# A change to a kernel

A Trainium2 kernel in raw Bass. Each change is traced through the code before it is run; then its result is given, and at the end why.

## The inputs

From the reference program:

~~~python
kernel_name = 'mk_seq_preln_d2_jaxref_r8_d9a99d'
~~~

The reference program's inputs, by name, type and shape:

~~~text
L0_attn_x: float32 [4, 1024, 128]
L0_attn_Wq: float32 [128, 128]
L0_attn_Wk: float32 [128, 128]
L0_attn_Wv: float32 [128, 128]
L0_attn_Wo: float32 [128, 128]
L0_ffn_Wq: float32 [128, 512]
L0_ffn_Wk: float32 [128, 512]
L0_ffn_Wv: float32 [128, 512]
L0_ffn_Wqa: float32 [128, 64]
L0_ffn_Wqb: float32 [64, 512]
L0_ffn_Wka: float32 [128, 64]
L0_ffn_Wkb: float32 [64, 512]
L0_ffn_Wg1a: float32 [128, 16]
L0_ffn_Wg1b: float32 [16, 512]
L0_ffn_bg1: float32 [512]
L0_ffn_Wg2a: float32 [128, 16]
L0_ffn_Wg2b: float32 [16, 512]
L0_ffn_bg2: float32 [512]
L0_ffn_We: float32 [128, 4]
L0_ffn_Wga: float32 [128, 64]
L0_ffn_Wgb: float32 [64, 512]
L0_ffn_norm_w: float32 [64]
L0_ffn_Wo: float32 [512, 128]
L1_attn_Wqkv_w: float32 [128, 384]
L1_attn_Wqkv_b: float32 [384]
L1_attn_out_w: float32 [128, 128]
L1_attn_out_b: float32 [128]
L1_attn_W_static: float32 [16, 8, 8]
L1_attn_Lambda_raw: float32 [16, 8, 8]
L1_attn_Gamma: float32 [16, 8, 8]
L1_attn_gate_w1: float32 [128, 64]
L1_attn_gate_b1: float32 [64]
L1_attn_gate_w2: float32 [64, 16]
L1_attn_gate_b2: float32 [16]
L1_ffn_Wg: float32 [16, 128]
L1_ffn_We_gate: float32 [16, 64, 128]
L1_ffn_We_up: float32 [16, 64, 128]
L1_ffn_We_down: float32 [16, 128, 64]
L1_ffn_Ws_gate: float32 [256, 128]
L1_ffn_Ws_up: float32 [256, 128]
L1_ffn_Ws_down: float32 [128, 256]
L1_ffn_Wsg: float32 [1, 128]
~~~

## The kernel

This version passes the check below. Parts that the changes do not touch are left out, as marked.

~~~python
from contextlib import ExitStack
import numpy as np
import concourse.bass as bass
from concourse import mybir
ALU = mybir.AluOpType
ACT = mybir.ActivationFunctionType
AX = mybir.AxisListType
F32 = mybir.dt.float32
BF16 = mybir.dt.bfloat16
P = 128
BANK = 512
EPS = 1e-5
HEADS, HD = 16, 8
GROUP = 4
GROUPS = HEADS // GROUP
WINDOW = 64
GLA_HEADS, GLA_D = 8, 64
PAIRS = GLA_HEADS // 2
GLA_CHUNK = 64
ROUTES = 4
# ... lines 21 to 25 left out
SPLIT = 3
NEG_ROW = 96
TWO_ONES = 1.0 + 127 * 2.0 ** -16
ATT_SCALE = float(1.0 / np.sqrt(HD))
class Signal:
    def __init__(self, sem, known):
        self.sem, self.known, self.count, self.at = sem, known, 0, {}
    def up(self, event, by=1):
        self.count += by
        self.at[event] = self.count
        return self.sem
# ... lines 37 to 41 left out
    def wait_ge(self, signal, event):
        value = signal.value(event)
        if value > self.passed.get(signal, 0):
            self.passed[signal] = value
            self.e.wait_ge(signal.sem, value)
def constant_columns():
# ... lines 48 to 50 left out
    mid = (r < GLA_CHUNK) * np.ones((1, 1))
# ... lines 52 to 85 left out
def window_order(batches, NT):
    units = [(b, g) for b in range(batches) for g in range(GROUPS)]
    maxima = [[("M", b, g, n) for n in range(NT)] for b, g in units]
    prepare = lambda b: [("norm", b)] + [("turn", b, h) for h in range(2)] + [("q", b), ("k", b)]
# ... lines 90 to 100 left out
    order = prepare(0) + [("L", 0, g) for g in range(GROUPS)] + opened(0) + maxima[0] + [("S", *units[0])]
    ahead = []
    for u in range(1, len(units)):
        rows = list(maxima[u])
# ... lines 105 to 110 left out
    for b, g in units:
        side = []
        if g == 0 and b:
            order += opened(b)
            side = finish(b - 1)
        if g == 1 and b + 1 < batches:
            side = prepare(b + 1)
# ... lines 118 to 133 left out
def build(nc, x_in, packed, x_out, place, batches, T, known):
    sizes = {k: a.shape[1] for k, a in packed.items()}
    NT = T // P
    HALVES = T // BANK
# ... lines 138 to 140 left out
    with ctx:
        def sb(name, shape, dt=F32):
            return ctx.enter_context(nc.sbuf_tensor(name, shape, dt))
        def signal(name):
            signals[name] = Signal(ctx.enter_context(nc.semaphore(name)), known and known[name])
            return signals[name]
        pe, dv, ac, gp, sp = (Queue(e) for e in (nc.tensor, nc.vector, nc.scalar, nc.gpsimd, nc.sync))
# ... lines 148 to 163 left out
        def w(name, a=0, b=None):
            layer, first, rows, cols = place[name]
            t = low_rank if layer == "l" else regions[REGION_OF[layer]]
            return t[0:rows, first + a:first + (cols if b is None else b)]
# ... lines 168 to 180 left out
        scratch = {s: nc.dram_tensor(f"scratch_{s}", (batches, SPLIT, P, T), BF16, kind="Internal").ap() for s in "qk"}
        whole = {s: nc.dram_tensor(f"whole_{s}", (batches, P, T), F32, kind="Internal").ap() for s in "qk"}
# ... lines 183 to 195 left out
        def act_constants(staged):
# ... lines 197 to 200 left out
            for n in BF_CONSTANTS:
                first = place[n][1]
# ... lines 203 to 211 left out
        xn_made, xn_turned, xnT_made = signal("xn_made"), signal("xn_turned"), signal("xnT_made")
# ... lines 213 to 241 left out
        def dve_norm_tiles(s, b, h):
            dv.wait_ge(norm_step, (s, b, 3))
            for n in range(4 * h, 4 * h + 4):
                if len(xn_order) >= 4:
                    dv.wait_ge(xn_turned, xn_order[-4])
                xn_order.append((s, b, n))
                nc.vector.tensor_scalar(xn[n % 4][:, :], x[:, b * NT + n, :], moments[:, n, 0:1], rstd[:, 3, n:n + 1],
                                        ALU.subtract, ALU.mult).then_inc(xn_made.up((s, b, n)), 1)
        def pool_norm_tiles(s, b, h):
            gp.wait_ge(norm_step, (s, b, 3))
            for n in range(4 * h, 4 * h + 4):
                if len(xn_order) >= 4:
                    gp.wait_ge(xn_turned, xn_order[-4])
                xn_order.append((s, b, n))
                nc.gpsimd.tensor_scalar(xn[n % 4][:, :], x[:, b * NT + n, :], moments[:, n, 0:1], rstd[:, 3, n:n + 1],
                                        ALU.subtract, ALU.mult).then_inc(xn_made.up((s, b, n)), 1)
# ... lines 258 to 271 left out
        rest = carve([P, T])
        parts = carve([P, SPLIT, T], BF16)
# ... lines 274 to 296 left out
        def window():
# ... lines 298 to 509 left out
            def act_program():
                left = None
                for item in order:
# ... lines 513 to 521 left out
                    elif kind in ("q", "k"):
                        b = item[1]
                        before = ("q", b) if kind == "k" else ("k", b - 1)
# ... lines 525 to 580 left out
            def sp_program():
                for item in order:
                    kind = item[0]
                    if kind in ("q", "k"):
                        b = item[1]
                        sp.wait_ge(split_step, (kind, b, "mid"))
                        sp.wait_ge(split_low, (kind, b, "low"))
                        nc.sync.dma_start(scratch[kind][b].rearrange("a p t -> p a t"), parts[:, :, :]).then_inc(
                            scratch_there[kind].up(b, 16), 16)
                    elif kind == "L":
                        _, b, g = item
                        heads = slice(g * GROUP, (g + 1) * GROUP)
                        sp.wait_ge(cleared, g)
                        if b:
                            sp.wait_ge(key_scored, last_scored(b - 1, g))
                        for side in "qk":
                            sp.wait_ge(scratch_there[side], b)
                            for row in range(SPLIT * SPLIT):
                                part = row // SPLIT if side == "q" else row % SPLIT
                                rows = scratch[side][b, part, g * GROUP * HD:(g + 1) * GROUP * HD, :]
                                nc.sync.dma_start(stacks[side][row * HD:(row + 1) * HD, heads, :],
                                                  rows.rearrange("(h d) t -> d h t", d=HD)).then_inc(
                                    stack_there[g].up(b, 16), 16)
                    elif kind == "S":
                        _, b, g = item
                        sp.wait_ge(neg_T_made, (b, g))
                        if b:
                            sp.wait_ge(key_scored, last_scored(b - 1, g))
                        sp.wait_ge(cleared, g)
                        for a in range(SPLIT):
                            nc.sync.dma_start(q_stack[NEG_ROW + a:NEG_ROW + a + 1, g * GROUP:(g + 1) * GROUP, :],
                                              neg_T[a * GROUP:(a + 1) * GROUP, :]).then_inc(
                                shift_there[g % 2].up((b, g), 16), 16)
            def pool_program():
                words = lambda ap: ap.rearrange("p h t -> p (h t)").bitcast(F32)
                for g in range(GROUPS):
# ... lines 617 to 623 left out
                    if g == 0:
                        nc.gpsimd.memset(v_nat[:, :, :, :], 0.0).then_inc(cleared.up("v_zero"), 1)
                        gp.wait_ge(cleared, "v_zero")
                        nc.gpsimd.memset(v_nat[:, :, :, HD:HD + 1], 1.0).then_inc(cleared.up("v"), 1)
# ... lines 628 to 634 left out
        PARTS = ((0, 0), (0, 1), (1, 0), (1, 1), (0, 2), (2, 0))
        SCORE = len(PARTS) * HD
        SHIFT = SCORE + SPLIT
        cq_stack = [carve([P, HEADS // 2, T], BF16) for i in range(2)]
        ck_stack = [carve([P, HEADS // 2, T], BF16) for i in range(2)]
        c_stacks = {"q": cq_stack, "k": ck_stack}
        c_full, c_vT, c_rest = carve([P, T]), carve([P, T]), carve([P, T])
        c_parts = carve([P, SPLIT, T], BF16)
        c_values = [carve([P, NT, HEADS, HD + 1]) for i in range(2)]
        c_max = carve([P, NT, 2, HEADS])
        c_neg = carve([P, NT, SPLIT * GROUP], BF16)
        c_neg_rest = carve([P, NT, GROUP])
        c_neg_T = [carve([SPLIT * GROUP, T], BF16) for i in range(2)]
        c_probs = [carve([P, 2 * BANK]) for i in range(4)]
        c_o_T = carve([P, GROUPS, T])
        c_att = [carve([P, 2, P]) for i in range(2)]
        c_attT = [carve([P, 2 * P]) for i in range(2)]
        c_share = [carve([P, 2, HEADS]) for i in range(2)]
        c_spread = {s: [carve([P, T]) for i in range(2)] for s in "kq"}
        c_y = carve([P, T])
        c_y_gated = c_rest
        c_beta_T = carve([P, T])
        c_hidden_T = c_beta_T[0:P // 2, :]
        c_alpha = [carve([P, NT, HEADS]) for i in range(2)]
        c_beta = c_rest[:, :].rearrange("p (n d) -> p n d", d=P)
        c_retain = carve([P, HD])
        c_bk = carve([P, 1])
# ... lines 662 to 667 stand in the diff
        c_shift_there = [signal(f"c_shift_there_{i}") for i in range(2)]
        c_valued, c_values_made, c_vT_made = signal("c_valued"), signal("c_values_made"), signal("c_vT_made")
        c_row_scored, c_max_taken, c_max_joined = signal("c_row_scored"), signal("c_max_taken"), signal("c_max_joined")
# ... lines 671 to 674 left out
        c_added, c_bias_added = signal("c_added"), signal("c_bias_added")
        c_gate_mm, c_gate_act, c_gate_step = signal("c_gate_mm"), signal("c_gate_act"), signal("c_gate_step")
        c_spread_there = {(s, i): signal(f"c_spread_there_{s}{i}") for s in "kq" for i in range(2)}
        c_kv_made, c_state_made, c_state_scaled = signal("c_kv_made"), signal("c_state_made"), signal("c_state_scaled")
        c_y_step, c_y_summed, c_y_gate = signal("c_y_step"), signal("c_y_summed"), signal("c_y_gate")
        c_beta_made = signal("c_beta_made")
        KEY_STEPS = [(c, j) for c in range(HALVES) for j in range((c + 1) * BANK // P)]
# ... lines 682 to 693 stand in the diff
                if u > 1:
                    rows.insert(2, ("S", *units[u - 1]))
                ahead += rows
            ahead.append(("S", *units[-1]))
# ... lines 698 to 723 stand in the diff
                        done += 1
                        while taken < len(ahead) and taken < (done + lead) * ratio:
                            order.append(ahead[taken])
                            taken += 1
                    if late:
                        order.append(late)
# ... lines 730 to 736 stand in the diff
            s = "c"
            order = causal_order()
            on_ring = ("turn", "q", "k", "gate1", "gate2", "beta", "vT", "v", "M", "S", "W", "att", "tp")
# ... lines 740 to 744 left out
            w_index = {item: i for i, item in enumerate(w_items)}
            chunk = lambda b, g, c: (b * GROUPS + g) * HALVES + c
            first_query = lambda c, j: max(c * BANK, j * P)
            last_W = lambda b, g: ("W", b, g, *KEY_STEPS[-1], 1)
# ... lines 749 to 754 stand in the diff
                    pe.wait_ge(xnT_made, (s, b, item[2]))
                elif kind in ("q", "k"):
                    pe.wait_ge(c_split, (kind, b, "high"))
                elif kind == "gate1":
                    pe.wait_ge(c_gate_act, (b, "gelu"))
                elif kind == "gate2":
                    pe.wait_ge(c_gate_step, (b, "bias"))
                elif kind == "beta":
                    pe.wait_ge(c_gate_act, (b, "beta"))
                elif kind == "vT":
# ... lines 765 to 769 left out
                elif kind == "S":
# ... lines 771 to 780 left out
            def pe_program():
# ... lines 782 to 784 left out
                for item in order:
# ... lines 786 to 819 left out
                    elif kind == "vT":
# ... lines 821 to 823 left out
                            mm = nc.tensor.matmul(ps[:, h * BANK:(h + 1) * BANK], w("c_wv"),
                                                  xnT_0[:, h * BANK:(h + 1) * BANK], start=True, stop=True)
                        mm.then_inc(c_projected.up(("vT", b)), 1)
# ... lines 827 to 832 left out
                    elif kind == "M":
                        _, b, g, n, k = item
                        pe.wait_ge(c_stack_there[b % 2], b)
# ... lines 836 to 879 left out
                    elif kind == "V":
# ... lines 881 to 886 left out
                        pe.wait_ge(c_cleared, ("ones", 1))
# ... lines 888 to 890 left out
                        for i in range(2):
                            weights = c_probs[w_index["W", b, g, c, j, i] % 4]
                            for r in range(2):
# ... lines 894 to 900 stand in the diff
                    elif kind == "att":
                        _, b, p = item
                        for n in (2 * p, 2 * p + 1):
                            for g in range(GROUPS):
# ... lines 905 to 908 left out
                    elif kind == "tp":
# ... lines 910 to 915 left out
                        if p:
                            pe.wait_ge(c_attT_made, (b, p - 1))
                            pe.wait_ge(c_y_gate, b)
                            for n in range(2):
                                t = 2 * (p - 1) + n
# ... lines 921 to 927 stand in the diff
                    nc.vector.memset(acc[i][:, :], 0.0).then_inc(c_sums_cleared.up("all"), 1)
                dv.wait_ge(weights_in[s], "all")
                dv.wait_ge(c_constant, "retain")
# ... lines 931 to 935 left out
                for item in order:
                    kind = item[0]
                    ps = slot.get(item)
                    if kind == "norm":
# ... lines 940 to 945 stand in the diff
                        dv.wait_ge(c_gate_mm, (b, 2))
                        if b >= 2:
                            dv.wait_ge(c_att_step, (b - 2, pairs - 1, "share"))
                        nc.vector.tensor_tensor(alpha[:, :, :], ps[:, 0:NT * HEADS].rearrange("p (n h) -> p n h", h=HEADS),
                                                w("c_gb2_row").unsqueeze(1).to_broadcast([P, NT, HEADS]), ALU.add).then_inc(
                            c_gate_step.up((b, "bias")), 1)
# ... lines 952 to 956 left out
                    elif kind == "vT":
                        b = item[1]
                        dv.wait_ge(c_projected, ("vT", b))
                        if b:
                            dv.wait_ge(c_kv_made, (b - 1, HD - 1))
                        nc.vector.tensor_scalar(c_vT[:, :], ps[:, :], w("c_bv"), None, ALU.add).then_inc(c_vT_made.up(b), 1)
                    elif kind == "v":
                        _, b, h = item
                        dv.wait_ge(c_valued, (b, h))
                        if b >= 2:
                            dv.wait_ge(c_weighed, ("V", b - 2, GROUPS - 1, *KEY_STEPS[-1]))
                        nc.vector.tensor_tensor(
                            c_values[b % 2][:, 4 * h:4 * h + 4, :, 0:HD],
                            ps[:, 0:BANK].rearrange("p (n h d) -> p n h d", n=4, d=HD),
                            w("c_bv_row").rearrange("p (h d) -> p h d", d=HD).unsqueeze(1).to_broadcast([P, 4, HEADS, HD]),
                            ALU.add).then_inc(c_values_made.up((b, h)), 1)
                    elif kind == "M":
                        _, b, g, n, k = item
                        part, a, c, h0, per = causal_pieces(n)[k]
                        width = c - a
                        src = ps[:, :].rearrange("p (r c) -> p r c", r=2)[:, :, 0:per * width]
                        dst = c_max[:, n, part, g * GROUP + h0:g * GROUP + h0 + 2 * per]
# ... lines 979 to 985 left out
                        if n == NT - 1 and k == len(causal_pieces(n)) - 1:
                            dv.wait_ge(c_max_taken, item)
                            late = c_max[:, NT // 2:NT, :, g * GROUP:(g + 1) * GROUP]
                            nc.vector.tensor_tensor(late[:, :, 0, :], late[:, :, 0, :], late[:, :, 1, :], ALU.min).then_inc(
                                c_max_joined.up((b, g)), 1)
                    elif kind == "scan":
                        _, b, j = item
                        sk = c_spread["k"][j % 2]
                        dv.wait_ge(c_kv_made, (b, j))
                        nc.vector.tensor_tensor_scan(sk[:, :], c_retain[:, j:j + 1].to_broadcast([P, T]), sk[:, :], 0.0,
                                                     ALU.mult, ALU.add).then_inc(c_state_made.up((b, j)), 1)
                    elif kind == "att":
                        _, b, p = item
                        view = ps[:, :].rearrange("p (n h c) -> p n h c", n=2, c=32)
                        share, at = c_share[p % 2], c_att[p % 2]
# ... lines 1001 to 1007 stand in the diff
                            dv.wait_ge(c_att_turned, (b, p - 2))
                        elif b:
                            dv.wait_ge(c_att_turned, (b - 1, pairs - 2 + p))
                        nc.vector.tensor_tensor(
                            at[:, :, :].rearrange("p n (h d) -> p n h d", d=HD), view[:, :, :, 0:HD],
                            share[:, :, :].unsqueeze(3).to_broadcast([P, 2, HEADS, HD]), ALU.mult).then_inc(
                            c_att_step.up((b, p, "scaled")), 1)
                    elif kind == "tp" and item[2]:
# ... lines 1016 to 1018 left out
                        dv.wait_ge(c_bias_added, b)
                        nc.vector.tensor_tensor(tiles, tiles, ps[:, BANK:BANK + 2 * P], ALU.add).then_inc(
                            c_added.up((b, p - 1)), 1)
            def act_program():
                nc.scalar.preload_act_table_set("natural_log_exp_and_others")
                ac.wait_ge(weights_in[s], "all")
                nc.scalar.activation(c_retain[:, :], w("c_lambda"), ACT.Exp).then_inc(c_constant.up("retain"), 1)
                nc.scalar.activation(c_bk[:, :], w("c_bk"), ACT.Copy, scale=ATT_SCALE).then_inc(c_constant.up("bk"), 1)
                ac.wait_ge(c_constant, "bk")
                for item in order:
                    kind = item[0]
                    ps = slot.get(item)
                    if kind == "norm":
                        act_norm(s, item[1])
                    elif kind == "turn":
                        _, b, h = item
                        if b:
                            ac.wait_ge(c_projected, ("vT", b - 1))
# ... lines 1037 to 1039 left out
                    elif kind in ("q", "k"):
                        b = item[1]
                        scale, bias = (ATT_SCALE, c_bk[:, :]) if kind == "k" else (1.0, w("c_bq"))
                        before = ("q", b) if kind == "k" else ("k", b - 1)
# ... lines 1044 to 1057 stand in the diff
                        b = item[1]
                        ac.wait_ge(c_gate_mm, (b, 1))
                        if b:
                            ac.wait_ge(c_gate_mm, (b - 1, 2))
                        if b >= 2:
                            ac.wait_ge(c_y_gate, b - 2)
                        nc.scalar.activation(c_hidden_T, ps[0:P // 2, :], ACT.Gelu, bias=w("c_gb1")).then_inc(
                            c_gate_act.up((b, "gelu")), 1)
                    elif kind == "gate2":
                        b = item[1]
                        nc.scalar.preload_act_table_set("natural_log_exp_and_others")
                        ac.wait_ge(c_gate_step, (b, "bias"))
                        nc.scalar.activation(c_alpha[b % 2][:, :, :], c_alpha[b % 2][:, :, :], ACT.Exp, scale=-1.0).then_inc(
                            c_gate_act.up((b, "exp")), 1)
                    elif kind == "beta":
                        b = item[1]
                        ac.wait_ge(c_gate_mm, (b, 3))
                        ac.wait_ge(c_gate_mm, (min(b + 1, batches - 1), 2))
                        nc.scalar.activation(c_beta_T[:, :], ps[:, :], ACT.Copy).then_inc(c_gate_act.up((b, "beta")), 1)
                    elif kind == "S":
# ... lines 1078 to 1080 left out
                        if u >= 2:
                            ac.wait_ge(c_shift_there[u % 2], ((u - 2) // GROUPS, (u - 2) % GROUPS))
                        nc.scalar.activation(c_neg_T[u % 2][:, :], ps[0:SPLIT * GROUP, :], ACT.Copy).then_inc(
# ... lines 1084 to 1100 left out
                    elif kind == "scale":
                        _, b, j = item
                        sk = c_spread["k"][j % 2]
                        ac.wait_ge(c_state_made, (b, j))
                        nc.scalar.activation(sk[:, :], sk[:, :], ACT.Identity, bias=w("c_static", j, j + 1),
                                             scale=w("c_gamma", j, j + 1)).then_inc(c_state_scaled.up((b, j)), 1)
                    elif kind == "tp" and item[2] < pairs:
# ... lines 1108 to 1110 left out
                            ac.wait_ge(c_mixed, (b, p - 2))
                        elif b:
                            ac.wait_ge(c_mixed, (b - 1, pairs - 2 + p))
                        nc.scalar.activation(c_attT[p % 2][:, :], ps[:, 0:2 * P], ACT.Copy).then_inc(
# ... lines 1115 to 1127 stand in the diff
                    if kind in ("q", "k"):
                        b = item[1]
# ... lines 1130 to 1151 stand in the diff
                        sp.wait_ge(c_neg_T_made, (b, g))
                        for r in range(2):
                            for p in range(2):
                                first = (2 * r + p) * SPLIT
                                nc.sync.dma_start(cq_stack[b % 2][64 * r + SCORE:64 * r + SHIFT, 2 * g + p, :],
                                                  c_neg_T[u % 2][first:first + SPLIT, :]).then_inc(
                                    c_shift_there[u % 2].up((b, g), 16), 16)
                    elif kind == "vT":
                        sp_fetch(item[1], 0)
                    elif kind == "kv" and item[2] + 1 < HD:
# ... lines 1162 to 1192 stand in the diff
                            c_split_pool.up((kind, b, "rest")), 1)
                        gp.wait_ge(c_split, (kind, b, "mid"))
                        gp.wait_ge(c_split_pool, (kind, b, "rest"))
                        nc.gpsimd.tensor_tensor(c_parts[:, 2, :], c_rest[:, :], c_parts[:, 1, :], ALU.subtract).then_inc(
                            c_split_pool.up((kind, b, "low")), 1)
                    elif kind == "M":
# ... lines 1199 to 1202 left out
                        view = heads(c_max[:, :, 0, g * GROUP:(g + 1) * GROUP])
                        left = heads(c_neg_rest[:, :, :])
                        part = lambda a: c_neg[:, :, :].rearrange("p n (r q a) -> p n r q a", r=2, a=SPLIT)[:, :, :, :, a]
# ... lines 1206 to 1208 left out
                        if u:
                            gp.wait_ge(c_neg_turned, ((u - 1) // GROUPS, (u - 1) % GROUPS))
                        nc.gpsimd.tensor_copy(part(0), view).then_inc(step(0), 1)
                        gp.wait_ge(c_neg_step, (b, g, 0))
                        nc.gpsimd.tensor_tensor(left, view, part(0), ALU.subtract).then_inc(step(1), 1)
                        gp.wait_ge(c_neg_step, (b, g, 1))
                        nc.gpsimd.tensor_copy(part(1), left).then_inc(step(2), 1)
                        gp.wait_ge(c_neg_step, (b, g, 2))
                        nc.gpsimd.tensor_tensor(part(2), left, part(1), ALU.subtract).then_inc(step(3), 1)
                        gp.wait_ge(c_neg_step, (b, g, 3))
                    elif kind == "kv":
# ... lines 1220 to 1222 left out
                        gp.wait_ge(c_spread_there["k", j % 2], (b, j))
                        nc.gpsimd.tensor_tensor(sk[:, :], sk[:, :], c_vT[:, :], ALU.mult).then_inc(c_kv_made.up((b, j)), 1)
                    elif kind == "read":
# ... lines 1226 to 1228 left out
                        gp.wait_ge(c_spread_there["q", j % 2], (b, j))
# ... lines 1230 to 1240 left out
                    elif kind == "less":
# ... lines 1242 to 1245 left out
                        if b + 1 < batches:
                            gp.wait_ge(c_split, ("k", b + 1, "mid"))
                            gp.wait_ge(c_split_pool, ("k", b + 1, "low"))
# ... lines 1249 to 1251 left out
                    elif kind == "gated":
                        b = item[1]
                        gp.wait_ge(c_gate_act, (b, "beta"))
                        gp.wait_ge(c_y_summed, (b, HD - 1))
                        nc.gpsimd.tensor_tensor(c_y_gated[:, :], c_y[:, :], c_beta_T[:, :], ALU.mult).then_inc(
# ... lines 1257 to 1263 left out
        def dve_softmax(key, src, dst, small, n):
# ... lines 1265 to 1268 left out
            nc.vector.tensor_tensor(dst, src, bc(small[:, 0, :]), ALU.subtract).then_inc(step("less"), 1)
# ... lines 1270 to 1276 left out
        def act_softmax_exp(key, dst):
            ac.wait_ge(route_step, (key, "less"))
# ... lines 1279 to 1296 left out
                nc.vector.tensor_copy(o, tmp_bf).then_inc(route_step.up((key, "part", a)), 1)
# ... lines 1298 to 1319 left out
        two = lambda shape: [carve(shape) for i in range(2)]
        gk, el, up, dn = two([P, BANK]), two([P, BANK]), two([P, BANK]), two([P, BANK])
# ... lines 1322 to 1354 left out
        def gla_order():
# ... lines 1356 to 1370 left out
            for b in range(batches):
                first, last = b * NT, (b + 1) * NT - 1
# ... lines 1373 to 1383 left out
        def gla():
# ... lines 1385 to 1599 left out
            def dve_program():
                for item in order:
# ... lines 1602 to 1661 left out
                        nc.vector.tensor_tensor(kn, proj, over_head(km[:, 0, :]), ALU.subtract).then_inc(step("less"), 1)
# ... lines 1663 to 1695 left out
                    elif kind == "mid":
                        dv.wait_ge(sum_exp, (t, 1, "decay"))
                        before = last_factor(t - 1)
# ... lines 1699 to 1740 left out
            def act_program():
                for item in order:
# ... lines 1743 to 1757 left out
                    elif kind == "rows_hot":
# ... lines 1759 to 1762 left out
                        rows = SPLIT * ROUTES
# ... lines 1764 to 1766 left out
                    elif kind == "rows_w":
                        ac.wait_ge(rows_turned, (kind, t))
                        rows = SPLIT * ROUTES
# ... lines 1770 to 1800 left out
                    elif kind == "sum":
# ... lines 1802 to 1812 left out
                        d, first = (1, 0) if i == 0 else (ROUTES, 1)
# ... lines 1814 to 1818 left out
                    elif kind == "k2t":
                        ac.wait_ge(gla_cleared, "pads")
                        for i, q in ((0, q1[t % 2]), (1, q2[t % 2])):
# ... lines 1822 to 1824 left out
                            for r in range(2):
                                rows = slice(r * GLA_D, (r + 1) * GLA_D)
# ... lines 1827 to 1835 left out
                    elif kind == "sc" and item[2] == 1 and t % NT:
# ... lines 1837 to 1839 left out
                        for r in range(2):
                            rows = slice(r * GLA_D, (r + 1) * GLA_D)
# ... lines 1842 to 1916 left out
        def moe_order():
            route = lambda b: [("norm", b), ("turn", b, 0), ("turn", b, 1), ("logits", b), ("second", b), ("rows", b)]
            order = route(0)
            for b in range(batches):
                side = route(b + 1) if b + 1 < batches else []
# ... lines 1922 to 1927 left out
        def moe():
# ... lines 1929 to 1936 left out
            index = {item: i for i, item in enumerate(i for i in order if i[0] == "hidden")}
            items = list(index)
# ... lines 1939 to 1949 left out
            def pe_program():
# ... lines 1951 to 1953 left out
                def down(item):
                    _, b, h, f = item
                    pe.wait_ge(hidden_step, (item, "weighed"))
                    if f == 0 and index[item]:
                        before = items[index[item] - 1]
# ... lines 1959 to 2028 left out
                nc.vector.scalar_tensor_tensor(rest_p, hot, -2.0, moe_p[:, :, :], ALU.mult, ALU.add).then_inc(step("rest"), 1)
# ... lines 2030 to 2033 left out
                nc.vector.tensor_tensor(hot, hot, moe_hot[:, 1, :, :], ALU.add).then_inc(step("both"), 1)
# ... lines 2035 to 2083 left out
            def act_program():
                for item in order:
# ... lines 2086 to 2094 left out
                    elif kind == "logits":
# ... lines 2096 to 2098 left out
                        if b:
                            ac.wait_ge(route_step, ((s, b - 1), "part", SPLIT - 1))
# ... lines 2101 to 2108 left out
                    elif kind == "hidden":
                        i = index[item]
                        ac.wait_ge(hidden_mm, (item, "gate"))
                        if i >= 2:
                            ac.wait_ge(hidden_step, (items[i - 2], "weighed"))
                        nc.scalar.activation(act[i % 2][:, :], ps[:, 0:BANK], ACT.Silu).then_inc(silu_made.up(item), 1)
            def pool_program():
                nc.gpsimd.memset(keep16[:, :, :], 1.0).then_inc(moe_cleared.up("ones"), 1)
                nc.gpsimd.memset(moe_rows[:, :, :], 0.0).then_inc(moe_cleared.up("rows"), 1)
                gp.wait_ge(moe_cleared, "ones")
                nc.gpsimd.memset(keep16[:, :, 0:1], 0.0).then_inc(moe_cleared.up("all"), 1)
            def sp_program():
                for item in items:
                    _, b, h, f = item
                    if f == MOE_TILES - 1:
                        tiles = slice(b * NT + 4 * h, b * NT + 4 * h + 4)
                        sp.wait_ge(moe_added, (b, h))
# ... lines 2126 to 2149 left out
        sp.wait_ge(stored, "all")
    return {name: dict(s.at) for name, s in signals.items()}
def pack(parts):
    place, width = {}, {}
    for name, a in parts.items():
# ... lines 2155 to 2157 left out
    out = {layer: np.zeros((P, n), np.float32) for layer, n in width.items()}
    for name, a in parts.items():
        layer, first, rows, cols = place[name]
        out[layer][:rows, first:first + cols] = a
    return out, place
def weight_columns(i):
    rows = lambda a: a.reshape(-1, P, a.shape[1]).transpose(1, 0, 2).reshape(P, -1)
    every = lambda v: np.tile(v.reshape(1, -1), (P, 1))
    col = lambda v: v.reshape(-1, 1)
# ... lines 2167 to 2172 stand in the diff
        "b_wq": i["L0_ffn_Wq"], "b_wk": i["L0_ffn_Wk"], "b_wv": i["L0_ffn_Wv"],
        "b_q2a": i["L0_ffn_Wqa"].T, "b_q2b": i["L0_ffn_Wqb"], "b_k2a": i["L0_ffn_Wka"].T, "b_k2b": i["L0_ffn_Wkb"],
        "b_g1a": i["L0_ffn_Wg1a"].T, "b_g1b": i["L0_ffn_Wg1b"], "b_g2a": i["L0_ffn_Wg2a"].T, "b_g2b": i["L0_ffn_Wg2b"],
# ... lines 2176 to 2188 stand in the diff
        "d_down": rows(down),
    }
def dram(nc, shape, packed):
    x_in = nc.dram_tensor("x_in", shape, F32, kind="ExternalInput").ap()
    w_in = {k: nc.dram_tensor(f"w_{k}", a.shape, F32, kind="ExternalInput").ap() for k, a in packed.items()}
    x_out = nc.dram_tensor("x_out", shape, F32, kind="ExternalOutput").ap()
    return x_in, w_in, x_out
def kernel(**inputs):
    import concourse.bacc as _bacc
    from concourse.bass_utils import run_bass_kernel_spmd as _run
    i = {k: np.asarray(v) for k, v in inputs.items()}
    x = np.ascontiguousarray(i["L0_attn_x"])
    packed, place = pack({**constant_columns(), **weight_columns(i)})
    B, T = x.shape[0:2]
# ... lines 2203 to 2206 left out
    r = _run(nc, [{"x_in": x, **{f"w_{k}": a for k, a in packed.items()}}], core_ids=[0])
    return r.results[0]["x_out"]
~~~

## The check

Each version is built for the chip and then run in the instruction-level simulator with its race detector on. The run must end, and the outputs must be finite and agree with the reference within bounds. A version can fail by a data race, a semaphore race, a deadlock, NaN or inf, wrong values, a read of memory that it has not written, or a refusal by the build. The simulator fills memory that was never written with NaN and refuses most reads of bytes that still belong to an earlier tile. The race detector takes semaphore waits and drains, with what follows from them, as order. Queue order serves between TensorE's matmuls and transposes, except in the row-tile case below; on another engine it does not order a compute instruction's write after an earlier compute instruction's read, whatever the distance. It also counts as data races, when nothing orders them, two engines on one PSUM bank and 32-partition quadrant, reads included; two matmuls from different row tiles of one tiling mode into one bank and quadrant; and two Pool instructions in which different Q7 cores both read or both write the same 16 partitions, the cores being counted from each operand's start partition. A wait on an engine's compute instruction covers its earlier compute instructions. Most reads of SBUF or PSUM bytes last written under another tensor's name are refused, padding included.

## Change 1, to the kernel above

~~~diff
--- before.py
+++ after.py
@@ -662,6 +662,7 @@
         c_cleared, c_sums_cleared, c_constant = signal("c_cleared"), signal("c_sums_cleared"), signal("c_constant")
         c_projected, c_full_made, c_split, c_split_pool = (signal("c_projected"), signal("c_full_made"), signal("c_split"),
                                                            signal("c_split_pool"))
+        c_split_first = signal("c_split_first")
         c_scratch_there = {s: signal(f"c_scratch_there_{s}") for s in "qk"}
         c_whole_there = {s: signal(f"c_whole_there_{s}") for s in "qk"}
         c_stack_there = [signal(f"c_stack_there_{i}") for i in range(2)]
@@ -682,12 +683,18 @@
         def causal_order():
             units = [(b, g) for b in range(batches) for g in range(GROUPS)]
             maxima = lambda u: [("M", *u, n, k) for n in range(NT) for k in range(len(causal_pieces(n)))]
-            prepare = lambda b: [[("norm", b), ("turn", b, 0)], [("turn", b, 1)], [("q", b)], [("k", b)], [("L", b)],
-                                 [("v", b, 0)], [("v", b, 1)], [("gate1", b)], [("gate2", b)]]
+            loads = lambda b, side: [[("L", b, side, i)] for i in range(len(PARTS) // 2)]
+            prepare = lambda b: ([[("norm", b)], [("turn", b, 0)], [("turn", b, 1)], [("q", b)], [("v", b, 0)]]
+                                 + [first + second for first, second in zip(
+                                     loads(b, "q") + loads(b, "k"),
+                                     [[], [("k", b)], [], [("v", b, 1)], [("gate1", b)], [("gate2", b)]])])
             pairs = NT // 2
             finish = lambda b: [[("att", b, 0)], [("att", b, 1)]] + [
                 [("tp", b, p)] + ([("att", b, p + 2)] if p + 2 < pairs else []) for p in range(pairs + 1)]
-            order = [i for step in prepare(0) for i in step] + [("vT", 0)] + maxima(units[0]) + [("S", *units[0])]
+            order = ([("norm", 0), ("turn", 0, 0), ("turn", 0, 1), ("q", 0)] + [i for step in loads(0, "q") for i in step]
+                     + [("k", 0)] + [i for step in loads(0, "k") for i in step]
+                     + [("v", 0, 0), ("v", 0, 1), ("gate1", 0), ("gate2", 0), ("vT", 0)] + maxima(units[0])
+                     + [("S", *units[0])])
             ahead = []
             for u in range(1, len(units)):
                 rows = maxima(units[u])
@@ -698,26 +705,28 @@
             lead, taken, done = 14, 0, 0
             ratio = (len(maxima(units[0])) + 1) / (2 * len(KEY_STEPS))
             late = None
-            for b, g in units:
-                side = [[] for s in KEY_STEPS]
-                if g == 0 and b:
+            side = [[] for u in units for k in KEY_STEPS]
+            for b in range(batches):
+                at = b * GROUPS * len(KEY_STEPS)
+                if b:
                     for i, items in enumerate(finish(b - 1)):
-                        side[i + 1] += items
-                if g == 1 and b + 1 < batches:
+                        side[at + 1 + i] += items
+                if b + 1 < batches:
                     for i, items in enumerate(prepare(b + 1)):
-                        side[i] += items
-                if g == GROUPS - 1:
-                    side[6].append(("less", b))
-                    side[8].append(("beta", b))
-                    side[11].append(("gated", b))
-                    if b + 1 < batches:
-                        side[9].append(("vT", b + 1))
-                for i in range(2):
-                    j, s = 2 * g + i, 5 * i
+                        side[at + 8 + i] += items
+                for j in range(HD):
+                    s = at + 6 * j - j % 2
                     side[s].append(("kv", b, j))
                     side[s + 2].append(("scan", b, j))
                     side[s + 3].append(("scale", b, j))
                     side[s + 4].append(("read", b, j))
+                end = at + (GROUPS - 1) * len(KEY_STEPS)
+                side[end + 6].append(("less", b))
+                side[end + 8].append(("beta", b))
+                side[end + 11].append(("gated", b))
+                if b + 1 < batches:
+                    side[end + 9].append(("vT", b + 1))
+            for b, g in units:
                 for k, (c, j) in enumerate(KEY_STEPS):
                     for i in range(2):
                         order.append(("W", b, g, c, j, i))
@@ -730,7 +739,7 @@
                         if late[4] == (late[3] + 1) * BANK // P - 1:
                             order.append(("A", *late[1:4]))
                     late = ("V", b, g, c, j)
-                    order += side[k]
+                    order += side[(b * GROUPS + g) * len(KEY_STEPS) + k]
             order += [late, ("A", *late[1:4])]
             return order + [i for step in finish(batches - 1) for i in step]
         def causal():
@@ -749,6 +758,7 @@
             unit = lambda b, g: b * GROUPS + g
             half = lambda r, rows: slice(64 * r, 64 * r + rows)
             pairs = NT // 2
+            split_done = lambda kind, b, part: (c_split_pool, (kind, b, part)) if b else (c_split_first, (kind, part))
             def pe_wait_free(item):
                 kind, b = item[0], item[1]
                 if kind == "turn":
@@ -894,7 +904,7 @@
                                 h = 2 * i + r
                                 mm = nc.tensor.matmul(
                                     acc[ci % 2][32 * h:32 * h + HD + 1, a - c * BANK:BANK],
-                                    c_values[b % 2][:, j, g * GROUP + h, :],
+                                    c_values[b % 2][:, j, r * HEADS // 2 + 2 * g + i, :],
                                     weights[:, r * BANK:r * BANK + (c + 1) * BANK - a],
                                     start=j == 0, stop=j == (c + 1) * BANK // P - 1, skip_group_check=True)
                         mm.then_inc(c_weighed.up(item), 1)
@@ -921,7 +931,7 @@
                                 o = ps[:, BANK + n * P:BANK + (n + 1) * P]
                                 nc.tensor.matmul(o, c_attT[(p - 1) % 2][:, n * P:(n + 1) * P], w("c_wo"),
                                                  start=True, stop=False)
-                                mm = nc.tensor.matmul(o, c_y_gated[:, t * P:(t + 1) * P], w("c_wo"), start=False, stop=True)
+                                mm = nc.tensor.matmul(o, c_y_gated[:, t * P:(t + 1) * P], w("c_wo_y"), start=False, stop=True)
                             mm.then_inc(c_mixed.up((b, p - 1)), 1)
             def dve_program():
                 for i in range(2):
@@ -940,6 +950,17 @@
                         if item[1]:
                             dv.wait_ge(xn_made, (s, item[1] - 1, NT - 1))
                         dve_norm(s, item[1])
+                    elif kind == "turn" and item[1] == 0:
+                        dve_norm_tiles(s, 0, item[2])
+                    elif kind in ("q", "k") and item[1] == 0:
+                        dv.wait_ge(c_split, (kind, 0, "high"))
+                        dv.wait_ge(c_full_made, (kind, 0))
+                        nc.vector.tensor_tensor(c_rest[:, :], c_full[:, :], c_parts[:, 0, :], ALU.subtract).then_inc(
+                            c_split_first.up((kind, "rest")), 1)
+                        dv.wait_ge(c_split, (kind, 0, "mid"))
+                        dv.wait_ge(c_split_first, (kind, "rest"))
+                        nc.vector.tensor_tensor(c_parts[:, 2, :], c_rest[:, :], c_parts[:, 1, :], ALU.subtract).then_inc(
+                            c_split_first.up((kind, "low")), 1)
                     elif kind == "gate2":
                         b = item[1]
                         alpha = c_alpha[b % 2]
@@ -1001,7 +1022,10 @@
                         dv.wait_ge(c_turned, (b, p))
                         nc.vector.reciprocal(share[:, :, :], view[:, :, :, HD]).then_inc(c_att_step.up((b, p, "inv")), 1)
                         dv.wait_ge(c_att_step, (b, p, "inv"))
-                        nc.vector.tensor_tensor(share[:, :, :], share[:, :, :], c_alpha[b % 2][:, 2 * p:2 * p + 2, :],
+                        by_pair = lambda ap: ap.rearrange("p n (r q) -> p n q r", r=2)
+                        nc.vector.tensor_tensor(share[:, :, :].rearrange("p n (q r) -> p n q r", r=2),
+                                                share[:, :, :].rearrange("p n (q r) -> p n q r", r=2),
+                                                by_pair(c_alpha[b % 2][:, 2 * p:2 * p + 2, :]),
                                                 ALU.mult).then_inc(c_att_step.up((b, p, "share")), 1)
                         dv.wait_ge(c_att_step, (b, p, "share"))
                         if p >= 2:
@@ -1044,14 +1068,14 @@
                         ac.wait_ge(c_projected, (kind, b))
                         if before[1] >= 0:
                             ac.wait_ge(c_whole_there[before[0]], before[1])
-                            ac.wait_ge(c_split_pool, (*before, "rest"))
+                            ac.wait_ge(*split_done(*before, "rest"))
                         nc.scalar.activation(c_full[:, :], ps[:, :], ACT.Identity, bias=bias, scale=scale).then_inc(
                             c_full_made.up((kind, b)), 1)
                         if before[1] >= 0:
                             ac.wait_ge(c_scratch_there[before[0]], before[1])
                         nc.scalar.activation(c_parts[:, 0, :], ps[:, :], ACT.Identity, bias=bias, scale=scale).then_inc(
                             c_split.up((kind, b, "high")), 1)
-                        ac.wait_ge(c_split_pool, (kind, b, "rest"))
+                        ac.wait_ge(*split_done(kind, b, "rest"))
                         nc.scalar.activation(c_parts[:, 1, :], c_rest[:, :], ACT.Copy).then_inc(
                             c_split.up((kind, b, "mid")), 1)
                     elif kind == "gate1":
@@ -1115,13 +1139,15 @@
                             c_attT_made.up((b, p)), 1)
             def sp_fetch(b, j):
                 for side in "kq":
-                    row = whole[side][b].rearrange("(h j) t -> h j t", j=HD)[:, j, :]
+                    row = whole[side][b].rearrange("(r j p) t -> j r p t", r=2, j=HD)[j]
                     sp.wait_ge(c_whole_there[side], b)
                     if (b, j) >= (0, 2):
                         pb, pj = (b, j - 2) if j >= 2 else (b - 1, HD - 2 + j)
                         sp.wait_ge(c_y_summed, (pb, pj))
-                    nc.sync.dma_start(c_spread[side][j % 2][:, :], row.unsqueeze(1).to_broadcast([HEADS, HD, T])).then_inc(
-                        c_spread_there[side, j % 2].up((b, j), 16), 16)
+                    for r in range(2):
+                        nc.sync.dma_start(c_spread[side][j % 2][64 * r:64 * r + 64, :],
+                                          row[r].unsqueeze(1).to_broadcast([HEADS // 2, HD, T])).then_inc(
+                            c_spread_there[side, j % 2].up((b, j), 16), 16)
             def sp_program():
                 for item in order:
                     kind = item[0]
@@ -1130,22 +1156,22 @@
                         sp.wait_ge(c_full_made, (kind, b))
                         nc.sync.dma_start(whole[kind][b], c_full[:, :]).then_inc(c_whole_there[kind].up(b, 16), 16)
                         sp.wait_ge(c_split, (kind, b, "mid"))
-                        sp.wait_ge(c_split_pool, (kind, b, "low"))
+                        sp.wait_ge(*split_done(kind, b, "low"))
                         nc.sync.dma_start(scratch[kind][b].rearrange("a p t -> p a t"), c_parts[:, :, :]).then_inc(
                             c_scratch_there[kind].up(b, 16), 16)
                     elif kind == "L":
-                        b = item[1]
-                        sp.wait_ge(c_cleared, ("shift", 1, 96))
+                        _, b, side, k = item
+                        sp.wait_ge(c_cleared, ("shift", b % 2, 96))
                         if b >= 2:
                             sp.wait_ge(c_key_scored, last_W(b - 2, GROUPS - 1))
-                        for side in "qk":
-                            sp.wait_ge(c_scratch_there[side], b)
-                            for i, parts in enumerate(PARTS):
-                                rows = scratch[side][b, parts["qk".index(side)]].rearrange("(p r d) t -> r d p t", r=2, d=HD)
-                                for r in range(2):
-                                    first = 64 * r + i * HD
-                                    nc.sync.dma_start(c_stacks[side][b % 2][first:first + HD, :, :], rows[r]).then_inc(
-                                        c_stack_there[b % 2].up(b, 16), 16)
+                        sp.wait_ge(c_scratch_there[side], b)
+                        for i in (2 * k, 2 * k + 1):
+                            rows = scratch[side][b, PARTS[i]["qk".index(side)]].rearrange("(r d p) t -> r d (p t)", r=2, d=HD)
+                            for r in range(2):
+                                first = 64 * r + i * HD
+                                nc.sync.dma_start(
+                                    c_stacks[side][b % 2][first:first + HD, :, :].rearrange("d p t -> d (p t)"),
+                                    rows[r]).then_inc(c_stack_there[b % 2].up(b, 16), 16)
                     elif kind == "S":
                         _, b, g = item
                         u = unit(b, g)
@@ -1162,31 +1188,35 @@
                         sp_fetch(item[1], item[2] + 1)
             def pool_program():
                 words = lambda ap: ap.rearrange("p h t -> p (h t)").bitcast(F32)
-                for i in range(2):
+                def clear(i):
                     for first in (32, 96):
                         nc.gpsimd.memset(words(ck_stack[i][first:first + 32, :, :]), TWO_ONES).then_inc(
                             c_cleared.up(("shift", i, first)), 1)
                         gp.wait_ge(c_cleared, ("shift", i, first))
                     nc.gpsimd.memset(c_values[i][:, :, :, HD:HD + 1], 1.0).then_inc(c_cleared.up(("ones", i)), 1)
                     gp.wait_ge(c_cleared, ("ones", i))
+                clear(0)
                 gp.wait_ge(weights_in[s], "all")
                 for item in order:
                     kind = item[0]
                     if kind == "turn":
                         _, b, h = item
-                        pool_norm_tiles(s, b, h)
+                        if b:
+                            pool_norm_tiles(s, b, h)
                         if h == HALVES - 1:
                             tiles = x[:, b * NT:(b + 1) * NT, :]
                             gp.wait_ge(xn_made, (s, b, NT - 1))
                             nc.gpsimd.tensor_tensor(tiles, tiles, w("c_bo_row").unsqueeze(1).to_broadcast([P, NT, P]),
                                                     ALU.add).then_inc(c_bias_added.up(b), 1)
-                    elif kind in ("q", "k"):
+                            if b == 0:
+                                gp.wait_ge(c_bias_added, 0)
+                                clear(1)
+                    elif kind in ("q", "k") and item[1]:
                         b = item[1]
                         before = ("q", b) if kind == "k" else ("k", b - 1)
                         gp.wait_ge(c_split, (kind, b, "high"))
                         gp.wait_ge(c_full_made, (kind, b))
-                        if before[1] >= 0:
-                            gp.wait_ge(c_split, (*before, "mid"))
+                        gp.wait_ge(c_split, (*before, "mid"))
                         if b >= 2:
                             gp.wait_ge(c_mixed, (b - 2, pairs - 1))
                         nc.gpsimd.tensor_tensor(c_rest[:, :], c_full[:, :], c_parts[:, 0, :], ALU.subtract).then_inc(
@@ -2167,6 +2197,9 @@
     qkv, bias = i["L1_attn_Wqkv_w"], i["L1_attn_Wqkv_b"]
     per_head = lambda a: a.reshape(P, HD)
     e_rows = lambda a: a.reshape(EXPERTS * EXPERT_HID, P)
+    sides = np.arange(HEADS).reshape(-1, 2).T.reshape(-1)
+    by_side = np.arange(P).reshape(-1, 2, HD).transpose(1, 0, 2).reshape(-1)
+    by_row = np.arange(P).reshape(-1, 2, HD).transpose(1, 2, 0).reshape(-1)
     down = np.concatenate([i["L1_ffn_We_down"].transpose(0, 2, 1).reshape(-1, P), i["L1_ffn_Ws_down"].T], 0)
     return {
         "a_wq": i["L0_attn_Wq"].T, "a_wk": i["L0_attn_Wk"].T, "a_wv": i["L0_attn_Wv"].T, "a_wo": i["L0_attn_Wo"].T,
@@ -2176,13 +2209,14 @@
         "b_ga": i["L0_ffn_Wga"].T, "b_gb": i["L0_ffn_Wgb"],
         "b_bg1": every(i["L0_ffn_bg1"]), "b_bg2": every(i["L0_ffn_bg2"]),
         "b_we": i["L0_ffn_We"], "b_norm": col(np.tile(i["L0_ffn_norm_w"], 2)), "b_wo": rows(i["L0_ffn_Wo"]),
-        "c_wq": qkv[:, 0:P], "c_wk": qkv[:, P:2 * P], "c_wv": qkv[:, 2 * P:],
-        "c_bq": col(bias[0:P]), "c_bk": col(bias[P:2 * P]), "c_bv": col(bias[2 * P:]), "c_bv_row": every(bias[2 * P:]),
-        "c_lambda": per_head(i["L1_attn_Lambda_raw"]), "c_gamma": per_head(i["L1_attn_Gamma"]),
-        "c_static": per_head(i["L1_attn_W_static"]),
+        "c_wq": qkv[:, 0:P][:, by_row], "c_wk": qkv[:, P:2 * P][:, by_row], "c_wv": qkv[:, 2 * P:][:, by_side],
+        "c_bq": col(bias[0:P][by_row]), "c_bk": col(bias[P:2 * P][by_row]), "c_bv": col(bias[2 * P:][by_side]),
+        "c_bv_row": every(bias[2 * P:][by_side]),
+        "c_lambda": per_head(i["L1_attn_Lambda_raw"])[by_side], "c_gamma": per_head(i["L1_attn_Gamma"])[by_side],
+        "c_static": per_head(i["L1_attn_W_static"])[by_side],
         "c_gw1": i["L1_attn_gate_w1"], "c_gb1": col(i["L1_attn_gate_b1"]),
-        "c_gw2": i["L1_attn_gate_w2"], "c_gb2_row": every(i["L1_attn_gate_b2"]),
-        "c_wo": i["L1_attn_out_w"], "c_bo_row": every(i["L1_attn_out_b"]),
+        "c_gw2": i["L1_attn_gate_w2"][:, sides], "c_gb2_row": every(i["L1_attn_gate_b2"][sides]),
+        "c_wo": i["L1_attn_out_w"], "c_wo_y": i["L1_attn_out_w"][by_side], "c_bo_row": every(i["L1_attn_out_b"]),
         "d_wg": np.concatenate([i["L1_ffn_Wg"], i["L1_ffn_Wsg"]], 0).T,
         "d_gate": np.concatenate([e_rows(i["L1_ffn_We_gate"]), i["L1_ffn_Ws_gate"]], 0).T,
         "d_up": np.concatenate([e_rows(i["L1_ffn_We_up"]), i["L1_ffn_Ws_up"]], 0).T,
~~~

### Trace

1. Hunks in order.
- New semaphore `c_split_first`.
- `causal_order`: L is split into three items per side, `prepare` has 11 steps, and the batch-0 prefix is rewritten.
- `side` becomes one flat list over all units, indexed by `(b * GROUPS + g) * len(KEY_STEPS) + k`.
- `split_done` picks the batch-0 or the later semaphore.
- V reads `c_values` at `r * HEADS // 2 + 2 * g + i`.
- The y matmul uses `c_wo_y`.
- DVE takes the batch-0 norm tiles and splits.
- `share` is multiplied by a permuted `c_alpha`.
- ACT and SP waits go through `split_done`.
- `sp_fetch` issues two 64-partition DMAs per side.
- L DMAs use `(r d p)` rows.
- Pool clears stack 1 later and skips the batch-0 norm and splits.
- Packed weights are permuted.

2. Does the batch-0 prefix lose an item? Old `prepare(0)` held norm, turns, q, k, L, v0, v1, gate1, gate2. The new prefix holds norm, turn 0, turn 1, q, three Lq, k, three Lk, `("v", 0, 0), ("v", 0, 1), ("gate1", 0), ("gate2", 0), ("vT", 0)`. Everything is present. In `prepare`, `zip` pairs six loads with six lists, so k, v1, gate1 and gate2 all survive.

3. Do the positions match? KEY_STEPS has 4+8=12 entries, so a batch is 48 steps. kv uses `at + 6 * j - j % 2`: 0, 5, 12, 17, 24, 29, 36, 41. The old 12g+5i gives the same numbers. The last read is at 45, and vT(b+1) is appended at 45 after it. finish takes 7 steps, 1 to 7. prepare(b+1) takes 8 to 18: norm 8, turns 9 and 10, q 11, v0 12, Lq0 13, Lq1 with k 14, Lq2 15, Lk0 with v1 16, Lk1 with gate1 17, Lk2 with gate2 18. The index stays below batches*48.

4. Can an M of batch 1 come before its loads? The lead is 14 W items. Unit 4's maxima start near W number 72-14=58, which is step 29, and the last L is at 18. No PE wait precedes its producer in the order.

5. Batch-0 split on DVE. Rest waits for `c_split (kind,0,"high")` and `c_full_made`; mid on ACT waits for `split_done` = `c_split_first (kind,"rest")`; low waits for mid and rest; SP waits for low. Could DVE rest of k overwrite `c_rest` while ACT mid of q reads it? ACT's high of k follows that mid, and DVE waits for high. The q low read on DVE and the q scratch DMA of `c_parts` are covered too, since ACT's high waits for `c_scratch_there["q"]`, which SP issued after low. `c_full` is rewritten only after `c_whole_there` and `c_split_first (q,"rest")`.

6. Handover to Pool at (q,1). Pool writes `c_rest` after `c_split (q,1,"high")`. ACT issued that after `c_scratch_there["k"]` 0, hence after DVE's (k,low). The printed waits on `c_split_pool` name b+1 (less), stand in Pool's q/k branch guarded by `item[1]`, or pass through `split_done`, so no batch-0 pool event is asked for in the printed lines.

7. Norm tiles. DVE raises `xn_made` for batch 0 and Pool for later batches. Is the second writer's increment ordered? Pool waits for `xn_made (s,0,NT-1)` before its bias add, so its batch-1 increments follow. The event counts need `dve_program` traced before `pool_program`; the definitions stand in that order, but the call lines are left out. DVE norm of batch 1 overwrites `moments` after `xn_made (s,0,7)`.

8. Clearing. `c_cleared` counts: shift 0 gives 1 and 2, ones 0 gives 3; clear(1) gives 4, 5, 6. L of batch 0 needs 2 and of batch 1 needs 5. V waits for `("ones", 1)`=6, which Pool reaches after turn (0,1) without needing any V. Each memset is followed by a wait, and `gp.wait_ge(c_bias_added, 0)` precedes clear(1), so Pool core regrouping between start partitions 0, 32 and 96 is ordered. Batch-1 stack rows 32 to 47 are loaded only after value 5; the two-ones at rows 48 to 50 remain.

9. q and k layout. `by_row` puts channel (2p+r)*8+d at position 64r+8d+p. L views `(r d p) t -> r d (p t)`: partition d, then p with step T, which merges with t. The destination `[first:first+8, :, :]` flattened is 8 by 8192, with pair p at its old column. Row i*8+d of side r therefore holds the same data as before. Each run is 16 KiB, 8 partitions, well below any descriptor count limit.

10. Spread. `(r j p) t -> j r p t` at j, then `row[r]` is [8,T], broadcast to [8,8,T] over 64 partitions: partition 64r+8p+d holds head 2p+r, channel j. `c_vT` uses `by_side`, position 64r+8p+d. They agree, and so do the lambda, gamma and static rows. The event count rises by 32 per fetch, and `up` records the last count under (b,j), so consumers wait for both DMAs. Reuse waits for `c_y_summed` of j-2.

11. V index. The old head was 4g+2i+r, whose pair is 2g+i and side r. New values sit at 8r+pair; `r * HEADS // 2` is 0 or 8. For g=3,i=1,r=1 this is 15, the old head 15; for g=1,i=0,r=1 it is 10, whose `sides` entry is 5 = 4+0+1. The accumulator row 32*h is unchanged, so attention output remains natural and `c_wo` unpermuted fits.

12. Gate. `sides` permutes gw2 and its bias, so alpha has order (r q). `by_pair` reads (n,q,r) with steps 16,1,8, against share's natural (q r). The shapes are both [P,2,8,2], three free dims as the neighbouring `"scaled"` multiply has. The beta side stays by_side, matching y; `c_wo_y` = out_w[by_side] supplies the right rows. The lines of `less` that form beta are left out.

13. Reuse moved earlier. L(B) waits for `last_W(B-2)`, v(B) for the last V of B-2, gate2(B) for share of B-2, gelu(B) for `c_y_gate` B-2, and Pool q(B) for `c_mixed (B-2, last)`. With finish(B-2) ending at step 7, none of these waits on something later in the order. Beside `c_cleared` and `last_W(B-2)`, SP's Lq items before k wait only for the q scratch, which needs nothing of k; ACT k waits for DMAs SP has already issued.

14. New name and space. `c_wo_y` is packed into layer c, [128,128] fp32, 512 bytes per partition more. Region sizes are left out and the total cannot be formed. One semaphore is added.

15. Weighing. No fault was found. The riskiest new access is Pool's batch-1 write of `c_rest` after DVE's batch-0 read; `ac.wait_ge(c_scratch_there[before[0]], before[1])` ahead of the high write closes it. The remaining doubt lies in the left-out trace order of the programs, the beta lines and the region space. The forecast is a pass.

Verdict before the run: it passes the check (chance of passing: 83 in 100).

### Result

The version passed the check. It also gave the right result on a Trainium2 chip.

## Why change 1 passed

A near version failed with a data race:

~~~text
RaceCondition: Serialization hazard (Pool instruction with Q7 core 2 writing SBUF partitions 32-47 then Pool instruction with Q7 core 0 writing SBUF partitions 32-47): the earlier instruction is Pool instruction #187 and engine Pool is only synchronized with Pool instructions through #186 when the current instruction issues; two Q7 cores both reading, or both writing, the same 16 SBUF partitions at the same time can corrupt data and hang the Pool engine (seen on trn2 hardware). Make the Pool engine wait for the earlier instruction's completion before it issues the current one.
Earlier instruction:
[cut]
~~~

From that version to this one:

~~~diff
--- before.py
+++ after.py
@@ -1210,4 +1210,5 @@
                                                     ALU.add).then_inc(c_bias_added.up(b), 1)
                             if b == 0:
+                                gp.wait_ge(c_bias_added, 0)
                                 clear(1)
                     elif kind in ("q", "k") and item[1]:
~~~

The easiest place to break is `clear(1)`, which this change moves behind Pool's batch-0 bias add. That add writes `tiles` of `x` from start partition 0, so its core 2 writes partitions 32-47. The first memset of `clear(1)` writes `ck_stack[i][first:first + 32, :, :]` with `first` = 32, so there core 0 writes partitions 32-47. `gp.wait_ge(c_bias_added, 0)` between them waits for the increment that the add carries.

The near version differs only by lacking that line. Its message names core 2, then core 0, on partitions 32-47, and says Pool is synchronized only through #186 while the earlier instruction is #187. The operands are cut off; #187 is likely the bias add and the later one the memset. The two write different buffers, so no data dependency asks for this wait: the rule is about Q7 cores sharing 16 partitions. It comes from the message and the stated check, cores being counted from the operand's start partition. Inside `clear`, `gp.wait_ge(c_cleared, ("shift", i, first))` separates starts 32, 96 and 0 in the same way. In the kernel before the change, both clears ran ahead of the Pool norm tiles, and the waits in that loop, the last on `("ones", i)`, protected them.

The trace in hindsight. The forecast was right. Step 8 decided it: it quotes `gp.wait_ge(c_bias_added, 0)` and ties it to the core regrouping between start partitions 0, 32 and 96. Step 15 ranked Pool's batch-1 write of `c_rest` as the riskiest access; its closing wait is real, but the near run shows the bias add before `clear(1)` was the nearer danger. Recounted and confirmed: 11 prepare steps at 8 to 18, kv at 0, 5, 12, 17, 24, 29, 36, 41, `c_cleared` values 1 to 6, and the head indices 15 and 10. Steps 4, 7, 12 and 14 rested in part on left-out lines: PE waits, the tracing order of the programs, the beta code, and region space. The pass settles these for this build and input.

To carry over. When a Pool instruction is moved behind another whose operand starts at a different partition, map the Q7 cores of both from their own start partitions; if different cores write the same 16 partitions, look for a Pool wait on the earlier completion, even where the buffers differ.
